# A change to a kernel

A Trainium2 kernel in raw Bass. Each change is traced through the code before it is run; then its result is given, and at the end why.

## The inputs

From the reference program:

~~~python
kernel_name = 'mk_seq_preln_d2_jaxref_r8_5be24e'
~~~

The reference program's inputs, by name, type and shape:

~~~text
L0_attn_hidden_states: float32 [4, 256, 512]
L0_attn_in_proj_w: float32 [18560, 512]
L0_attn_conv_w: float32 [10240, 1, 4]
L0_attn_conv_b: float32 [10240]
L0_attn_dt_bias: float32 [128]
L0_attn_A_log: float32 [128]
L0_attn_D: float32 [128]
L0_attn_norm_w: float32 [8192]
L0_attn_out_proj_w: float32 [512, 8192]
L0_ffn_c1_w: float32 [16, 512]
L0_ffn_c2_w: float32 [1792, 16]
L0_ffn_w1: float32 [1792, 512]
L0_ffn_w2t: float32 [1792, 512]
L1_attn_Wq_c: float32 [192, 512]
L1_attn_bq_c: float32 [192]
L1_attn_Wq_up: float32 [6144, 192]
L1_attn_bq_up: float32 [6144]
L1_attn_Wkv_c: float32 [128, 512]
L1_attn_bkv_c: float32 [128]
L1_attn_Wkv_up: float32 [8192, 64]
L1_attn_bkv_up: float32 [8192]
L1_attn_Wo: float32 [512, 128]
L1_attn_bo: float32 [512]
L1_ffn_weight: float32 [512, 512]
L1_ffn_bias: float32 [512]
L1_ffn_centroids: float32 [64, 512]
L1_ffn_assignments: int32 [512]
~~~

## The kernel

This version passes the check below. Parts that the changes do not touch are left out, as marked.

~~~python
from contextlib import ExitStack
import concourse.bass as bass
from concourse import mybir
ALU = mybir.AluOpType
ACT = mybir.ActivationFunctionType
F32 = mybir.dt.float32
BF16 = mybir.dt.bfloat16
F32R = mybir.dt.float32r
I32 = mybir.dt.int32
AX_X = mybir.AxisListType.X
P = 128
D = 512
KD = D // P
TOK = 1024
NB, SEQ = 4, 256
CH = 128
NU = TOK // CH
# ... lines 18 to 20 left out
TPG = INTER0 // G0 // P
NT = G0 * TPG
PPG = TPG // 2
BPG = TPG + 1
NBLK = G0 * BPG
EPS = 1e-5
F1, SP1 = 1792, 32
# ... lines 28 to 33 stand in the diff
NV = 2 * NB * NPAIR
QROWS = QL - P + 1
QB = QL - P
NC = 64
A, B, C, E, Y0, Y1, T, S = range(8)
XB, GB, LB, YB = 0, 2, 4, 6
BCAT = 4
# ... lines 41 to 43 left out
WO_TO = ((A, C, E, T), (Y0, Y1, T, S))
class Link:
    def __init__(self, eng, sem):
        self.eng, self.sem, self.at, self.n = eng, sem, 0, 0
    def __call__(self, ins):
        self.n += 1
        ins.then_inc(self.sem, 1)
        self.eng.wait_ge(self.sem, self.at + self.n)
def bass_layers(nc, d, out):
    with ExitStack() as ctx:
# ... lines 54 to 57 left out
        PS = ctx.enter_context(nc.psum_tensor("PS", [P, 8, 512], F32))
        x = sb("x", [P, KD, TOK])
        sq = sb("sq", [P, KD, TOK])
        xnh = sb("xnh", [P, KD, TOK], F32R)
        xnl = sb("xnl", [P, KD, TOK], F32R)
# ... lines 63 to 65 left out
        zl = sb("zl", [P, 2, TOK], F32R)
        woh = sb("woh", [P, 2, D], F32R)
        wol = sb("wol", [P, 2, D], F32R)
        cst = sb("cst", [P, 4 * P + SP1 + 8])
        identF, causal, onesD, ones = (cst[:, n * P:(n + 1) * P] for n in range(4))
        rev = cst[:, 4 * P:4 * P + SP1]
        epsc = cst[:, 4 * P + SP1:4 * P + SP1 + 1]
        identB = sb("identB", [P, P], BF16)
        ARW = 25960
        arena = sb("arena", [P, ARW])
        class Room:
            def __init__(self):
                self.at = 0
            def __call__(self, *shape, dt=F32):
# ... lines 80 to 83 left out
                v = arena[:, self.at:self.at + words]
                self.at += words
                assert self.at <= ARW, self.at
# ... lines 87 to 101 left out
        dtT = r(NU, H0)
        aT = r(NU, H0)
# ... lines 104 to 107 left out
        early = r.at
# ... lines 109 to 112 left out
        xdt = r(NU, P)
# ... lines 114 to 116 left out
        r2.at = early
# ... lines 118 to 124 left out
        xn = r(KD, TOK)
        sdn = r(TOK)
        LNW = r.at
        r = Room()
        r.at = LNW
        c1 = r(KD, P)
        c2 = r(F1)
        low_rows = r(1)
        mx = r(2, 2 * QF // SP1)
        eq = r(2, 2 * QF, dt=BF16)
        eqT = r(2, FT1 // 2, P, dt=BF16)
        ahead = r(P, dt=BF16)
# ... lines 137 to 143 stand in the diff
        r.at = LNW
        w_qc = r(KD, QL)
        w_kvc = r(KD, P)
        projected = r.at
        bq = r(2)
        bkv = r(1)
        bv = r(NH)
# ... lines 151 to 159 left out
        assert r.at <= chosen
        r.at = chosen
# ... lines 162 to 164 left out
        rounded_off = r.at
        osum = r(TOK)
        lasting = r.at
        kvT = r(NU, KVL)
        w_v = r(2, DV)
        qcAh, qcBh, kvh = (xnh[:, n] for n in range(3))
        qcAl, qcBl, kvl = (xnl[:, n] for n in range(3))
        lABh, lABl = (v.rearrange("p a (n c) -> p a n c", n=4) for v in (woh, wol))
        wvh, wvl = lABl[:, :, 1], lABl[:, :, 3]
        oTh, oTl = xnh[:, 3], xnl[:, 3]
        qh, ql = (zh, wh), (zl, wl)
        pr = r(4, 2, SEQ)
# ... lines 177 to 180 left out
        pT = r(4, 2, SEQ)
        r = Room()
        r.at = LNW
# ... lines 184 to 187 left out
        assert r.at <= projected
        r.at = chosen
# ... lines 190 to 192 left out
        assert r.at <= rounded_off
        r.at = lasting
        lg = r(HALF)
        es = r(NU, NC)
        cmx = r(NU)
        csum = r(NU)
        hit = r(NU, NC)
        qsel = r(NU)
        diag = r(NU, P)
# ... lines 202 to 204 left out
        w_dh, w_dl = (v.rearrange("p a b -> p (a b)").rearrange("p (k d) -> p k d", k=KD) for v in (zh, zl))
        dn = r(KD, TOK)
        s = {n: sem("s_" + n) for n in (
            "cst_in x_in0 x_in1 first_in prm_in x1 ln_h ln_l w_in whi wlo wo_in wohi wolo zhi zlo x2 x3 x4 x4p ln_mean ln_m ln_mw ln_rc ln_rw ln_xc ln_sq ln_var ln_sd ln_xn link "
# ... lines 209 to 211 left out
            "f_in c2_in c1_set c2_r c1_ps t1h t1 in_ps mx eq eqT_ps eqT first_ps mT w_f0 w_f1 h_ps hs hs_h hs_l fw1h fw1l fw2h fw2l f_out "
# ... lines 213 to 218 left out
        def half(h):
            return slice(h * HALF, (h + 1) * HALF)
        def col(n):
            return slice(n * P, (n + 1) * P)
        def chunk(h, c):
            return slice(h * HALF + c * P, h * HALF + (c + 1) * P)
        def in_chunks(v):
            return v.rearrange("p k (c t) -> p k c t", t=P)
        def wide_row(first, at):
# ... lines 228 to 233 stand in the diff
            return v.rearrange("p (b t) -> p b t", t=SEQ)
        FREED = {"act": "sqd", "dve": "used yv", "pool": "ssq zlo"}
        decay = nc.dram_tensor("decay", [H0, TOK], F32).ap()
        woh_last, wol_last = (v[:, 1].rearrange("p (a c) -> p a c", a=2) for v in (wh, wl))
        def both(v):
            return v.rearrange("p (q t) -> p q t", q=2)
        def pair_of(bank):
# ... lines 241 to 257 left out
        def _(sp):
# ... lines 259 to 272 left out
            def rows(k, tile):
                sp.dma_start(rowB[:, 2 * k:2 * k + 2], decay[2 * tile:2 * tile + 2].unsqueeze(0).to_broadcast([P, 2, TOK]))\
# ... lines 275 to 302 left out
            for n in range(4):
                sp.dma_start(c2[32 * n:32 * n + RANK], d["c2"]).then_inc(s["c2_in"], 16)
            for n in range(4):
                sp.dma_start(c1[:, :, 32 * n:32 * n + RANK], d["c1"]).then_inc(s["f_in"], 16)
            def heads_load(i):
                k = i % 2
                sp.dma_start(w_h[:, k, :, 0:QL], d["w_h"][i][:, :, 0:QL]).then_inc(s[f"w_h{k}"], 16)
                sp.dma_start(w_h[:, k, :, QL:], d["w_h"][i][:, :, P:HW]).then_inc(s[f"w_h{k}"], 16)
# ... lines 311 to 329 stand in the diff
                if 2 <= i < NPAIR:
                    sp.wait_ge(s["cb_l"], 2 * i - 2)
                    sp.wait_ge(s["qb"], i - 1)
                    heads_load(i)
                if i:
                    if i > 2:
                        sp.wait_ge(s["wvl"], i - 2)
# ... lines 337 to 347 left out
        def _(po):
            freed_first(po, "pool")
            nc.gpsimd.memset(sumsq, 0.0).then_inc(s["ssz"], 1)
            po.wait_ge(s["ssz"], 1)
            po.wait_ge(s["ln_var"], 2)
            nc.gpsimd.memset(sq[:, :, :], 0.0).then_inc(s["sq_set"], 1)
            def low(order):
                po.wait_ge(s["whi"], order + 1)
                k = (order + 1) % 2
                nc.gpsimd.tensor_tensor(wl[:, k], w_raw, wh[:, k].bitcast(F32), ALU.subtract).then_inc(s["wlo"], 1)
            def from_end(t, k):
                po.wait_ge(s[f"rows{k}"], 16 * (t // 2) + 16)
                end = rowB[:, 2 * k:2 * k + 2].rearrange("p h (b t) -> p b t h", t=SEQ)[:, :, CH - 1]
                nc.gpsimd.tensor_tensor(fromend[:, k], end, aT[:, 0::2, 2 * t:2 * t + 2], ALU.subtract).then_inc(s["fromend"], 1)
            def squares(t):
                po.wait_ge(s["sqd"], t + 2)
                po.wait_ge(s["ssq"], t + 1)
                nc.gpsimd.tensor_tensor(sumsq, sumsq, ysq, ALU.add).then_inc(s["ssq"], 1)
            def z_low(t, k):
                po.wait_ge(s["zhi"], t + 1)
                nc.gpsimd.tensor_tensor(zl[:, k], zt[:, k], zh[:, k].bitcast(F32), ALU.subtract).then_inc(s["zlo"], 1)
            def wo_low(q, low=wol[:, :, :], high=woh[:, :, :]):
                po.wait_ge(s["wohi"], q + 1)
                nc.gpsimd.tensor_tensor(low, wo_raw, high.bitcast(F32), ALU.subtract)\
# ... lines 372 to 391 left out
            po.wait_ge(s["ln_l"], 2)
# ... lines 393 to 395 left out
            po.wait_ge(s["dt_sb"], 3)
            groups(group)
            for n in range(2 * KD):
                h, m = divmod(n, KD)
                if n == 0:
                    po.wait_ge(s["rows0"], 16 * (NT // 2) + 16)
                if m == 0:
                    po.wait_ge(s[f"x_in{h}"], 32)
                po.wait_ge(s["ol_m"], n + 1)
                nc.gpsimd.tensor_tensor(x[:, m, half(h)], x[:, m, half(h)], sq[:, m, half(h)], ALU.add).then_inc(s["x1"], 1)
# ... lines 406 to 419 stand in the diff
                nc.gpsimd.tensor_tensor(wl[:, k, c], w_f[:, k, c], wh[:, k, c].bitcast(F32), ALU.subtract)\
                    .then_inc(s[low], 1)
# ... lines 422 to 427 stand in the diff
                nc.gpsimd.tensor_tensor(wvl[:, k], w_v[:, k], wvh[:, k].bitcast(F32), ALU.subtract).then_inc(s["wvl"], 1)
            for i in range(NPAIR):
                po.wait_ge(s["cb_h"], i + 1)
                if i:
                    po.wait_ge(s["cb_l"], 2 * i)
                if i >= 2:
                    values_low(i - 2)
                k, R = i % 2, slice(QB, P)
                nc.gpsimd.tensor_tensor(lABl[:, k, 0::2], lAB[:, k, 0::2], lABh[:, k, 0::2].bitcast(F32), ALU.subtract)\
                    .then_inc(s["cb_l"], 1)
                po.wait_ge(s["cb_l"], 2 * i + 1)
                nc.gpsimd.tensor_tensor(lABh[R, k, 1::2], lAB[R, k, 1::2], lABh[R, k, 1::2].bitcast(F32), ALU.subtract)\
                    .then_inc(s["cb_l"], 1)
            po.wait_ge(s["cb_l"], 2 * NPAIR)
            for i in range(NPAIR - 2, NPAIR):
                values_low(i)
            for k in range(KD):
                po.wait_ge(s["wd_h"], k + 1)
                nc.gpsimd.tensor_tensor(w_dl[:, k], w_d[:, k], w_dh[:, k].bitcast(F32), ALU.subtract).then_inc(s["wd_l"], 1)
            po.wait_ge(s["ln_h"], 6)
            nc.gpsimd.tensor_tensor(xnl[:, :, half(1)], xn[:, :, half(1)], xnh[:, :, half(1)].bitcast(F32), ALU.subtract)\
                .then_inc(s["ln_l"], 1)
            for m in range(KD):
                po.wait_ge(s["dn_m"], m + 1)
                nc.gpsimd.tensor_tensor(x[:, m, half(0)], x[:, m, half(0)], dn[:, m, half(0)], ALU.add).then_inc(s["x4p"], 1)
        @block.tensor
        def _(pe):
            mm = nc.tensor.matmul
            filler = ones.bitcast(BF16)
            def busy(n, bank):
                for _ in range(n):
                    mm(PS[:, bank, 3 * P:], filler[:, 0:P], filler[:, 0:P], start=True, stop=True)
            def narrow(bank, at, ones_of, v, h):
                for k in range(v.shape[1]):
                    for c in range(4):
                        last = mm(PS[32 * c:32 * c + 32, bank, at:at + P], ones_of[:, 0:32], v[:, k, chunk(h, c)],
                                  start=(k == 0), stop=(k == v.shape[1] - 1))
                return last
            def widen(first, at, v):
                for c in range(4):
                    R = slice(32 * c, 32 * c + 1)
                    last = mm(PS[:, first + c, at:at + P], ones[R], v[R], start=True, stop=True)
                return last
            def widen_pair(j, v):
                for q in range(2):
                    c = 2 * q + j
                    R = slice(32 * c, 32 * c + 1)
                    last = mm(PS[:, T + q, col(j)], ones[R], v[R], start=True, stop=True)
# ... lines 476 to 487 left out
            def layernorm(n, ready, clear=None, sd=sdn):
# ... lines 489 to 500 left out
                busy(22, S)
# ... lines 502 to 509 left out
                pe.wait_ge(s["ln_xn"], 2 * n + 1)
                busy(60, B)
            def project(bank, w, h):
                for k in range(KD):
                    last = mm(PS[:, bank], w[:, k], xn[:, k, half(h)], start=(k == 0), stop=(k == KD - 1))
                return last
            def split(bank, terms, pause=None):
                for n, (ah, al, bh, bl) in enumerate(terms):
                    if pause and n == len(terms) - 1:
                        pause()
                    mm(PS[:, bank], ah, bh, start=(n == 0), stop=False)
                    mm(PS[:, bank], ah, bl, start=False, stop=False)
                    last = mm(PS[:, bank], al, bh, start=False, stop=(n == len(terms) - 1))
                return last
            def weigh_in(bank, k, part, h, pause=None):
                return split(bank, [(wh[:, k, col(part * KD + kk)], wl[:, k, col(part * KD + kk)],
                                     xnh[:, kk, half(h)], xnl[:, kk, half(h)]) for kk in range(KD)], pause)
# ... lines 527 to 531 left out
            for h in range(2):
                pe.wait_ge(s["ln_l"], h + 1)
# ... lines 534 to 538 left out
            def out_part(m, bank):
                for h in range(2):
                    last = split(bank + h, [(woh[:, kk, col(m)], wol[:, kk, col(m)], zh[:, kk, half(h)], zl[:, kk, half(h)])
# ... lines 542 to 646 left out
            for u in range(NU):
# ... lines 648 to 658 left out
            for h in range(2):
                busy(8 + 14 * h, LB + 1)
                pe.wait_ge(s["sqd"], NT + 1 + h)
                for k, v in enumerate((sumsq, ysq)):
                    for c in range(4):
                        last = mm(PS[32 * c:32 * c + 32, LB + h, col(2)], ones[:, 0:32], v[:, chunk(h, c)], start=(k == 0), stop=(k == 1))
# ... lines 665 to 667 left out
            def last_part(n):
                h, m = divmod(n, KD)
# ... lines 670 to 678 left out
                split(XB + n % KD, [(woh_last[:, kk, col(m)], wol_last[:, kk, col(m)], zh[:, kk, half(h)], zl[:, kk, half(h)])
                                    for kk in range(2)]).then_inc(s["ol_ps"], 1)
            def c1_part(h, bank, ks):
                for k in ks:
                    last = mm(PS[:, bank], c1[:, k], xn[:, k, half(h)], start=(k == 0), stop=(k == KD - 1))
                if k == KD - 1:
                    last.then_inc(s["c1_ps"], 1)
            def in_part(v):
                u, q = divmod(v, 2)
# ... lines 688 to 697 stand in the diff
            pe.wait_ge(s["yv"], NT + 2)
            for h in range(2):
                last = widen(LB, h * P, sd[:, col(h)])
            last.then_inc(s["rows_w"], 1)
            for n in range(1, 7):
                last_part(n)
            pe.wait_ge(s["x1"], KD)
# ... lines 705 to 712 left out
            busy(20, S)
            pe.wait_ge(s["x1"], 2 * KD)
            mean(1, 1)
            busy(10, S)
# ... lines 717 to 723 left out
            busy(20, S)
            pe.wait_ge(s["f_in"], 16 * 4)
            pe.wait_ge(s["ln_xn"], 3)
# ... lines 727 to 732 left out
            pe.wait_ge(s["ln_xn"], 4)
            c1_part(1, Y0, range(2))
            def turn_part(v):
                pe.wait_ge(s["eq"], v + 1)
                if v >= 2:
                    pe.wait_ge(s["eqT"], v - 1)
                for n in range(FT1 // 2):
                    last = nc.tensor.transpose(PS[:, T + v % 2].bitcast(BF16)[:, col(n)], eq[:, v % 2, col(n)], identB[:, :])
                last.then_inc(s["eqT_ps"], 1)
            def first_part(v):
                pe.wait_ge(s["eqT"], v + 1)
                if v:
                    pe.wait_ge(s["mT"], v)
                else:
                    pe.wait_ge(s["t1"], 3)
                for bank, blocks in ((Y0, slice(0, 4)), (Y1, slice(4, FT1 // 2))):
                    n = (blocks.stop - blocks.start) * P
                    last = mm(PS[:, bank, 0:n], ahead, eqT[:, v % 2, blocks], start=True, stop=True)
                last.then_inc(s["first_ps"], 1)
            def hidden(n, pause=None):
                pe.wait_ge(s["fw1l"], n + 1)
# ... lines 754 to 787 stand in the diff
                if n == FT1 + 3:
                    pe.wait_ge(s["ln_m"], 5)
                    widen_pair(0, sdn[:, col(0)]).then_inc(s["rows_w"], 1)
                if n == FT1 + 4:
                    pe.wait_ge(s["rows_w"], 2)
                    widen_pair(1, sdn[:, col(0)]).then_inc(s["ln_mw"], 1)
                if n == FT1 + 6:
                    pe.wait_ge(s["ln_sq"], 5)
                    narrow(T, 2 * P, onesD, sq, 0).then_inc(s["ln_var"], 1)
                if n == FT1 + 9:
                    pe.wait_ge(s["ln_rc"], 5)
                    widen_pair(0, sdn[:, col(2)]).then_inc(s["rows_w"], 1)
# ... lines 800 to 806 stand in the diff
                for k in range(KD):
                    for n in range(2):
                        last = mm(PS[n * QB:(n + 1) * QB, bank], w_qc[:, k, P:QL], xn[:, k, half(h)], start=(k == 0), stop=(k == KD - 1))
                last.then_inc(s["qc_ps"], 1)
            def latent_kv(h, bank):
                project(bank, w_kvc, h).then_inc(s["qc_ps"], 1)
            def keys_turned():
                pe.wait_ge(s["qc"], 6)
                for u in range(NU):
                    last = nc.tensor.transpose(PS[:, S, u * KVL:(u + 1) * KVL], kv[0:KVL, col(u)], identF[0:KVL, 0:KVL])
                last.then_inc(s["qc_ps"], 1)
            def fold(i):
# ... lines 819 to 823 left out
                for n in range(4):
                    last = mm(PS[:, B, SEQ + n * KVL:SEQ + (n + 1) * KVL], w[:, n // 2, col(n % 2)], w[:, n // 2, 2 * P + 1:],
# ... lines 826 to 828 left out
                if i == 0:
                    pe.wait_ge(s["a_in"], 16 * 11)
                    mm(PS[KVL:, B, KVL:KVL + NH], bias_rows, identF[0:NH, 0:NH], start=True, stop=True).then_inc(s["qb_ps"], 1)
                last.then_inc(s["cb_ps"], 1)
            def fold_bias(i, at):
                w = w_h[:, i % 2]
                for hh in range(2):
                    last = mm(PS[0:KVL, B, at + hh:at + hh + 1], w[:, hh, 2 * P + 1:], w[:, hh, 2 * P:2 * P + 1], start=True, stop=True)
                last.then_inc(s["qb_ps"], 1)
            def query(i, j):
                h, hh = divmod(j, 2)
# ... lines 840 to 846 left out
                R = slice(0, QB)
# ... lines 848 to 851 left out
                mm(to, lABh[:, k, a], qcAh[:, half(h)], start=True, stop=False)
                mm(to, lABh[:, k, a], qcAl[:, half(h)], start=False, stop=False)
                mm(to, lABl[:, k, a], qcAh[:, half(h)], start=False, stop=False)
                mm(to, lABh[:, k, b], qcBh[:, half(h)], start=False, stop=False)
                mm(to, lABh[:, k, b], qcBl[:, half(h)], start=False, stop=True).then_inc(s["q_ps"], 1)
            def scores(w):
                i, v = divmod(w, 2 * NB)
                b, hh = divmod(v, 2)
# ... lines 860 to 867 left out
                for q in range(2):
                    to, c, keys = PS[:, C + w % 2, q * SEQ:(q + 1) * SEQ], col(2 * b + q), slice(b * SEQ, (b + 1) * SEQ)
                    mm(to, qh[i % 2][:, hh, c], kvh[:, keys], start=True, stop=False)
                    mm(to, qh[i % 2][:, hh, c], kvl[:, keys], start=False, stop=False)
                    last = mm(to, ql[i % 2][:, hh, c], kvh[:, keys], start=False, stop=True)
                last.then_inc(s["s_ps"], 1)
            def turn_p(w):
# ... lines 875 to 879 left out
                for kt in range(2):
                    for q in range(2):
                        last = nc.tensor.transpose(PS[:, T + w % 2, kt * SEQ + q * P:kt * SEQ + (q + 1) * P],
                                                   pr[:, w % 4, q, col(kt)], identF)
                last.then_inc(s["pT_ps"], 1)
            def values(g, i, v):
# ... lines 886 to 891 left out
                elif v == fold_step(i) + 2 and i + 2 < NPAIR:
                    pe.wait_ge(s["cb"], i + 3)
                    fold_bias(i + 2, SEQ)
# ... lines 895 to 898 left out
                for kt in range(2):
                    for hh in range(2):
                        last = mm(PS[hh * KVL:(hh + 1) * KVL, B, 0:SEQ], kvT[:, 2 * b + kt], pT[:, (2 * g + hh) % 4, kt],
                                  start=(kt == 0), stop=(kt == 1))
                last.then_inc(s["pv_ps"], 1)
            def sum_up(i, h):
# ... lines 905 to 907 left out
                mm(PS[:, Y0 + h], wvh[:, k], oTh[:, half(h)], start=(i == 0), stop=False)
                mm(PS[:, Y0 + h], wvl[:, k], oTh[:, half(h)], start=False, stop=False)
                mm(PS[:, Y0 + h], wvh[:, k], oTl[:, half(h)], start=False, stop=(i == NPAIR - 1)).then_inc(s["wv_ps"], 1)
            def project_out(h):
# ... lines 912 to 916 left out
                for m in range(KD):
                    mm(PS[:, WO_TO[h][m]], w_oT[:, col(m)], osum[:, half(h)], start=True, stop=True).then_inc(s["wo_ps"], 1)
            fold(0)
            pe.wait_ge(s["a_in"], 16 * 11)
            pe.wait_ge(s["ln_xn"], 5)
# ... lines 922 to 933 left out
            pe.wait_ge(s["ln_xn"], 6)
# ... lines 935 to 965 left out
            def dense(m, h):
# ... lines 967 to 973 left out
                pe.wait_ge(s["ln_l"], 5 + h)
# ... lines 975 to 1005 left out
            pe.wait_ge(s["ln_xn"], 7)
# ... lines 1007 to 1013 left out
            pe.wait_ge(s["ln_xn"], 8)
# ... lines 1015 to 1034 left out
        def _(ac):
            act = nc.scalar.activation
            freed_first(ac, "act")
            def mean(n, h, bank, at=P, sd=sdn):
                ac.wait_ge(s["ln_mean"], 2 * n + h + 1)
                act(sd[:, col(h)], PS[:, bank, at:at + P], ACT.Copy).then_inc(s["ln_m"], 1)
# ... lines 1041 to 1043 left out
            def root(n, h, bank, at=P, sd=sdn):
                ac.wait_ge(s["ln_var"], 2 * n + h + 1)
                act(sd[:, col(2 + h)], PS[:, bank, at:at + P], ACT.Sqrt, bias=epsc).then_inc(s["ln_sd"], 1)
# ... lines 1047 to 1056 left out
            for h in range(2):
                ac.wait_ge(s["ln_xn"], h + 1)
                act(xnh[:, :, half(h)], xn0[:, :, half(h)], ACT.Copy).then_inc(s["ln_h"], 1)
            def high(order):
                k = (order + 1) % 2
                ac.wait_ge(s["w_in"], 16 * order + 16)
                act(wh[:, k], w_raw, ACT.Copy).then_inc(s["whi"], 1)
# ... lines 1064 to 1089 left out
            def z_high(t, k):
                ac.wait_ge(s["zd"], t + 1)
                act(zh[:, k], zt[:, k], ACT.Copy).then_inc(s["zhi"], 1)
# ... lines 1093 to 1109 left out
            def wo_high(q, high=woh[:, :, :]):
                ac.wait_ge(s["wo_in"], 16 * q + 16)
                act(high, wo_raw, ACT.Copy).then_inc(s["wohi"], 1)
# ... lines 1113 to 1185 left out
            for q in range(2):
                ac.wait_ge(s["dt_T"], q + 1)
                act(dtT[:, 4 * q:4 * q + 4], PS[:, YB + q].rearrange("p (u h) -> p u h", u=4), ACT.Copy).then_inc(s["dt_sb"], 1)
# ... lines 1189 to 1191 left out
            act(aT.rearrange("p (q u) h -> p q (u h)", q=2), pair_of(YB), ACT.Copy).then_inc(s["dt_sb"], 1)
# ... lines 1193 to 1204 left out
            def last_high(h):
                ac.wait_ge(s["o_ps"], 2 * NT - 4)
                ac.wait_ge(s["zd"], NT + h)
                act(zh[:, 1, half(h)], zt[:, 1, half(h)], ACT.Copy).then_inc(s["zhi"], 1)
# ... lines 1209 to 1211 left out
            def t1_high(h, bank):
                ac.wait_ge(s["c1_ps"], h + 1)
                act(t1h[:, half(h)], PS[:, bank], ACT.Copy).then_inc(s["t1h"], 1)
# ... lines 1215 to 1227 left out
            def turned_part(v):
                ac.wait_ge(s["eqT_ps"], v + 1)
                if v >= 2:
                    ac.wait_ge(s["first_ps"], v - 1)
                act(eqT[:, v % 2], PS[:, T + v % 2].bitcast(BF16)[:, 0:F1 // 2].rearrange("p (c t) -> p c t", t=P), ACT.Copy)\
                    .then_inc(s["eqT"], 1)
            def mask_part(v):
                u, q = divmod(v, 2)
                ac.wait_ge(s["first_ps"], v + 1)
                act(maskT[:, q * FT1 // 2:(q + 1) * FT1 // 2, col(u)],
                    PS[:, Y0:Y0 + 2].rearrange("p q (c t) -> p (q c) t", t=P)[:, 0:FT1 // 2], ACT.Relu).then_inc(s["mT"], 1)
            def rounded(n, part, done):
                k, c = n % 2, slice(part * KD * P, (part + 1) * KD * P)
                ac.wait_ge(s[f"w_f{k}"], 16 * (n // 2) + 16)
# ... lines 1242 to 1274 stand in the diff
                    square(2, 0)
                if n == FT1 + 7:
                    root(2, 0, T, 2 * P)
            def latent_A(h, bank):
                ac.wait_ge(s["qc_ps"], 3 * h + 1)
                act(qcA[:, half(h)], PS[:, bank], ACT.Identity, bias=bq[:, 0:1]).then_inc(s["qc"], 1)
                ac.wait_ge(s["qc"], 3 * h + 1)
                act(qcAh[:, half(h)], qcA[:, half(h)], ACT.Copy).then_inc(s["qc_h"], 1)
            def latent_B(h, bank):
# ... lines 1284 to 1286 left out
                act(qcBh[:, half(h)], qcB[:, half(h)], ACT.Copy).then_inc(s["qc_h"], 1)
            def latent_kv(h, bank):
# ... lines 1289 to 1291 left out
                act(kvh[:, half(h)], kv[:, half(h)], ACT.Copy).then_inc(s["qc_h"], 1)
            def fold(i):
# ... lines 1294 to 1297 left out
                act(lAB[:, k, :, 0:KVL], PS[:, B, SEQ:].rearrange("p (n c) -> p n c", n=4), ACT.Copy).then_inc(s["cb"], 1)
                ac.wait_ge(s["cb"], i + 1)
                ac.wait_ge(s[f"w_h{k}"], 80 * (i // 2) + 80)
                act(lABh[:, k], lAB[:, k], ACT.Copy).then_inc(s["cb_h"], 1)
                if i < 2:
                    fold_bias(i, 0)
            def fold_bias(i, at):
                ac.wait_ge(s["qb_ps"], i + 2)
                if i == 0:
                    act(biasT[KVL:], PS[KVL:, B, KVL:KVL + NH], ACT.Copy)
                act(biasT[0:KVL, i::NPAIR], PS[0:KVL, B, at:at + 2], ACT.Copy).then_inc(s["qb"], 1)
            def values_high(i):
# ... lines 1310 to 1313 left out
                act(wvh[:, k], w_v[:, k], ACT.Copy).then_inc(s["wvh"], 1)
            def query(i, j):
                h, hh = divmod(j, 2)
# ... lines 1317 to 1320 left out
            def exp(w):
# ... lines 1322 to 1324 left out
                for q in range(2):
                    last = act(pr[:, w % 4, q], PS[:, C + w % 2, q * SEQ:(q + 1) * SEQ], ACT.Exp,
# ... lines 1327 to 1329 left out
            def copy(w):
# ... lines 1331 to 1333 left out
                act(pT[:, w % 4], PS[:, T + w % 2].rearrange("p (a b) -> p a b", a=2), ACT.Copy).then_inc(s["pT"], 1)
            def value(g):
                i, b = divmod(g, NB)
# ... lines 1337 to 1339 left out
                act(oTh[:, b * SEQ:(b + 1) * SEQ], PS[:, B, 0:SEQ], ACT.Copy).then_inc(s["oT"], 1)
            def dense_high(k):
                ac.wait_ge(s["s_ps"], 2 * NB * (NPAIR - 1))
                ac.wait_ge(s["d_in"], 16 * 5)
                act(w_dh[:, k], w_d[:, k], ACT.Copy).then_inc(s["wd_h"], 1)
# ... lines 1345 to 1356 left out
            for w in range(0, NV + 6, 2):
                i, v = divmod(w, 2 * NB)
# ... lines 1359 to 1362 left out
                if w == 2:
                    ac.wait_ge(s["qc_ps"], 7)
                    act(kvT, PS[:, S].rearrange("p (u c) -> p u c", u=NU), ACT.Copy).then_inc(s["qc"], 1)
# ... lines 1366 to 1369 left out
                elif v == fold_step(i) + 2 and i + 2 < NPAIR:
                    fold_bias(i + 2, SEQ)
# ... lines 1372 to 1383 left out
                if w == 0:
                    latent_B(1, Y1)
                    latent_kv(1, S)
# ... lines 1387 to 1391 left out
            def logits(h):
                ac.wait_ge(s["ct_ps"], 2 * h + 1)
                act(lg[:, h * SEQ:(h + 1) * SEQ], PS[:, A, h * SEQ:(h + 1) * SEQ], ACT.Copy).then_inc(s["ct_sb"], 1)
# ... lines 1395 to 1402 left out
            def high_half(h):
                ac.wait_ge(s["ln_xn"], 7 + h)
                act(xnh[:, :, half(h)], xn[:, :, half(h)], ACT.Copy).then_inc(s["ln_h"], 1)
# ... lines 1406 to 1418 left out
            act(qrow, PS[:, C], ACT.Copy).then_inc(s["ct_e"], 1)
        @block.vector
        def _(ve):
            V = nc.vector
            freed_first(ve, "dve")
            tt, ts, stt = V.tensor_tensor, V.tensor_scalar, V.scalar_tensor_tensor
            link = Link(ve, s["link"])
            def across(v, shape):
                return v.to_broadcast(list(shape))
# ... lines 1428 to 1431 left out
            def inverse(n, h, sd=sdn):
                ve.wait_ge(s["ln_sd"], 2 * n + h + 1)
                V.reciprocal(sd[:, col(2 + h)], sd[:, col(2 + h)]).then_inc(s["ln_rc"], 1)
            def scaled(n, h, xn=xn):
                ve.wait_ge(s["ln_rw"], 2 * n + h + 1)
                tt(in_chunks(xn[:, :, half(h)]), in_chunks(xn[:, :, half(h)]), wide_row(4 * h, 0), ALU.mult)\
                    .then_inc(s["ln_xn"], 1)
# ... lines 1439 to 1446 left out
            V.memset(ones, 1.0).then_inc(s["dt_set"], 1)
# ... lines 1448 to 1452 left out
            V.tensor_copy(wh[:, 0, w0], w_dt).then_inc(s["dt_set"], 1)
            ve.wait_ge(s["dt_set"], 2)
            tt(wl[:, 0, w0], w_dt, wh[:, 0, w0].bitcast(F32), ALU.subtract).then_inc(s["dt_set"], 1)
            layernorm(0, xn0, sd)
            for h in range(2):
                ve.wait_ge(s["ln_h"], h + 1)
                tt(xnl[:, :, half(h)], xn0[:, :, half(h)], xnh[:, :, half(h)].bitcast(F32), ALU.subtract)\
                    .then_inc(s["ln_l"], 1)
# ... lines 1461 to 1478 left out
            tt(dtv, dtv, dtl, ALU.add).then_inc(s["dt_dt"], 1)
# ... lines 1480 to 1507 left out
            def turned(t):
                ve.wait_ge(s["T_ps"], t + 1)
                tt(xdt.rearrange("p u (h c) -> p u h c", h=2), pair_of(YB).rearrange("p q (u h c) -> p (q u) h c", u=4, h=2),
                   across(dtT[:, :, bass.ds(2 * t, 2)].unsqueeze(3), (P, NU, 2, HP)), ALU.mult).then_inc(s["xdt"], 1)
            def weigh(t, hh, bank=LB):
                ve.wait_ge(s["exps"], 3 * t + hh + 1)
                by = GT[:, t // TPG % 2]
                if hh < 2:
                    tt(both(ring[:, hh]), pair_of(bank), both(by[:, 0:TOK]), ALU.mult).then_inc(s["used"], 1)
# ... lines 1517 to 1520 left out
            def out_sum(m, bank, count):
                ve.wait_ge(s["o_ps"], count)
                tt(both(sq[:, m]), both(sq[:, m]), pair_of(bank), ALU.add).then_inc(s["oacc"], 1)
            def diagonal(g, bank):
                ve.wait_ge(s["G_ps"], 2 * g + 1)
                tt(GT[:, g % 2, 0:TOK].rearrange("p (u t) -> p u t", u=NU), pair_of(bank).rearrange("p q (u t) -> p (q u) t", u=4),
                   across(causal.unsqueeze(1), (P, NU, P)), ALU.mult).then_inc(s["gtm"], 1)
            def beside(g):
                ve.wait_ge(s["G_ps"], 2 * g + 2)
                V.tensor_copy(GT[:, g % 2, TOK:], PS[:, GB]).then_inc(s["gtm"], 1)
# ... lines 1531 to 1613 left out
            def last_low(h):
                ve.wait_ge(s["zhi"], NT + h)
                tt(zl[:, 1, half(h)], zt[:, 1, half(h)], zh[:, 1, half(h)].bitcast(F32), ALU.subtract).then_inc(s["z_last"], 1)
            def last_inverse(h):
                ve.wait_ge(s["f0_sd"], h + 1)
                V.reciprocal(sd[:, col(h)], sd[:, col(h)]).then_inc(s["f0_rc"], 1)
            def last_sum(n):
                h, m = divmod(n, KD)
                o = sq[:, m, half(h)]
                ve.wait_ge(s["ol_ps"], n + 1)
                tt(o, o, PS[:, XB + n % KD], ALU.add).then_inc(s["ol_x"], 1)
# ... lines 1625 to 1628 left out
                tt(o, o, PS[:, LB:LB + 4, col(h)], ALU.mult).then_inc(s["ol_m"], 1)
            def t1_sum(h, bank):
                if h == 0:
                    ve.wait_ge(s["c2_r"], 1)
                ve.wait_ge(s["t1h"], h + 1)
                stt(t1[:, half(h)], t1h[:, half(h)].bitcast(F32), low_rows, PS[:, bank], ALU.mult, ALU.add).then_inc(s["t1"], 1)
# ... lines 1635 to 1647 left out
            for n in range(4):
                V.memset(low_rows[32 * n:32 * n + 32], -float(n % 2))
            link(V.memset(ahead, 0.0))
            for b in range(4):
                R = slice(32 * b, 32 * b + SP1)
                last = stt(ahead[R, R], identF[R, R], 2.0, causal[R, R], ALU.mult, ALU.subtract)
            last.then_inc(s["t1"], 1)
            inverse(1, 0)
            scaled(1, 0)
            inverse(1, 1)
# ... lines 1658 to 1664 stand in the diff
                ve.wait_ge(s["in_ps"], v + 1)
                scores = PS[:, 2 * q:2 * q + 2, 0:QF].rearrange("p b (g i) -> p b g i", i=SP1)
                top = mx[:, q].rearrange("p (b g) -> p b g", b=2)
                V.tensor_reduce(top, scores, AX_X, ALU.max).then_inc(s["mx"], 1)
                ve.wait_ge(s["mx"], v + 1)
                if v >= 2:
# ... lines 1671 to 1681 stand in the diff
            def second_sum(h):
                ve.wait_ge(s["f_out"], FT1 * h + FT1)
# ... lines 1684 to 1689 stand in the diff
                    ve.wait_ge(s["ln_mw"], 5)
                    tt(in_pairs(xn[:, :, half(0)]), in_pairs(x[:, :, half(0)]), paired_row(), ALU.subtract).then_inc(s["ln_xc"], 1)
                if n == FT1 + 8:
                    inverse(2, 0)
                if n == FT1 + 11:
                    ve.wait_ge(s["ln_rw"], 5)
                    tt(in_pairs(xn[:, :, half(0)]), in_pairs(xn[:, :, half(0)]), paired_row(), ALU.mult).then_inc(s["ln_xn"], 1)
            second_sum(1)
            ve.wait_ge(s["x2"], 2)
            def latent_low(n, h):
                dst, src, high = ((qcAl, qcA, qcAh), (qcBl, qcB, qcBh), (kvl, kv, kvh))[n]
                ve.wait_ge(s["qc_h"], 3 * h + n + 1)
                tt(dst[:, half(h)], src[:, half(h)], high[:, half(h)].bitcast(F32), ALU.subtract).then_inc(s["qc_l"], 1)
            la = link
            def query(i, j):
                h, hh = divmod(j, 2)
                ve.wait_ge(s["qp"], 4 * i + j + 1)
                stt(ql[i % 2][:, hh, half(h)], PS[:, query_bank(i, j)], biasT[:, hh * NPAIR + i:hh * NPAIR + i + 1],
                    qh[i % 2][:, hh, half(h)].bitcast(F32), ALU.add, ALU.subtract).then_inc(s["ql"], 1)
            def value_low(g):
                i, b = divmod(g, NB)
                to = slice(b * SEQ, (b + 1) * SEQ)
# ... lines 1712 to 1714 left out
                tt(oTl[:, to], PS[:, B, 0:SEQ], oTh[:, to].bitcast(F32), ALU.subtract).then_inc(s["oT_l"], 1)
            def top(w):
                ve.wait_ge(s["s_ps"], w + 1)
                la(V.tensor_reduce(mxv[:, w % 4], PS[:, C + w % 2].rearrange("p (q t) -> p q t", q=2), AX_X, ALU.max))
                ts(nmx[:, w % 4], mxv[:, w % 4], -float(DN + DR) ** -0.5, None, ALU.mult).then_inc(s["nmx"], 1)
            def norm(w):
                ve.wait_ge(s["p_e"], w + 1)
                la(V.reciprocal(rinv[:, w % 4], rs[:, w % 4]))
                tt(pr[:, w % 4], pr[:, w % 4], across(rinv[:, w % 4].unsqueeze(2), (P, 2, SEQ)), ALU.mult)\
                    .then_inc(s["p_n"], 1)
            link(V.reduce_sum(bvs, bv, AX_X))
# ... lines 1726 to 1733 left out
            for w in range(NV + 5):
                if w < NV:
                    top(w)
# ... lines 1737 to 1760 left out
            link(V.tensor_copy(asf[0:NC], asg[0:NC]))
            ts(oneh[0:NC], asf[0:NC], iop[0:NC], None, ALU.is_equal).then_inc(s["csel"], 1)
# ... lines 1763 to 1769 left out
            ve.wait_ge(s["ln_h"], 5)
            tt(xnl[:, :, half(0)], xn[:, :, half(0)], xnh[:, :, half(0)].bitcast(F32), ALU.subtract).then_inc(s["ln_l"], 1)
# ... lines 1772 to 1774 left out
            logits = PS[:, B].rearrange("p (u c) -> p u c", u=NU)
            link(V.tensor_reduce(cmx, logits, AX_X, ALU.max))
            tt(es, logits, across(cmx.unsqueeze(2), (P, NU, NC)), ALU.subtract).then_inc(s["ct_mx"], 1)
            ve.wait_ge(s["ct_e"], 1)
            link(V.reduce_sum(csum, es, AX_X))
            link(ts(csum, csum, 0.01, None, ALU.mult))
            tt(hit, es, across(csum.unsqueeze(2), (P, NU, NC)), ALU.is_gt).then_inc(s["hit"], 1)
            ve.wait_ge(s["hit"], 1)
            link(V.tensor_reduce(qsel, hit, AX_X, ALU.max))
            tt(diag, across(identF.unsqueeze(1), (P, NU, P)), across(qsel.unsqueeze(2), (P, NU, P)), ALU.mult)\
# ... lines 1785 to 1788 left out
            link(V.tensor_copy(rsel, PS[:, A, 0:KD]))
# ... lines 1790 to 1834 left out
    L["w_f"] = c(np.concatenate([tiles(f("L0_ffn_w1")).reshape(FT1, P, KD * P), f("L0_ffn_w2t").reshape(FT1, P, D)], 2))
# ... lines 1836 to 1872 left out
~~~

## The check

Each version is built for the chip and then run in the instruction-level simulator with its race detector on. The run must end, and the outputs must be finite and agree with the reference within bounds. A version can fail by a data race, a semaphore race, a deadlock, NaN or inf, wrong values, a read of memory that it has not written, or a refusal by the build. The simulator fills memory that was never written with NaN and refuses most reads of bytes that still belong to an earlier tile. The race detector takes semaphore waits and drains, with what follows from them, as order. Queue order serves between TensorE's matmuls and transposes, except in the row-tile case below; on another engine it does not order a compute instruction's write after an earlier compute instruction's read, whatever the distance. It also counts as data races, when nothing orders them, two engines on one PSUM bank and 32-partition quadrant, reads included; two matmuls from different row tiles of one tiling mode into one bank and quadrant; and two Pool instructions in which different Q7 cores both read or both write the same 16 partitions, the cores being counted from each operand's start partition. A wait on an engine's compute instruction covers its earlier compute instructions. Most reads of SBUF or PSUM bytes last written under another tensor's name are refused, padding included.

## Change 1, to the kernel above

~~~diff
--- before.py
+++ after.py
@@ -28,6 +28,7 @@
 FT1 = F1 // P
 QF = F1 // 4
 NF = 2 * FT1
+NPC = FT1 // 2 * NU // 2
 RANK = 16
 NH, QL, KVL, DN, DR, DV = 32, 192, 64, 128, 64, 128
 NPAIR = NH // 2
@@ -137,7 +138,7 @@
         chosen = r.at
         maskT = r(FT1, TOK, dt=BF16)
         t1, t1h = zh[:, 0], zh[:, 1]
-        c2r = zl.rearrange("p k t -> p (k t)")[:, 0:F1]
+        c2r = [v.rearrange("p k t -> p (k t)")[:, 0:F1 // 2] for v in (woh, wol)]
         w_f = r(2, KD * P + D)
         hs = r(2, HALF)
         r = Room()
@@ -228,6 +229,8 @@
             return PS[:, first:first + 4, at:at + P].unsqueeze(1).to_broadcast([P, KD, 4, P])
         def in_pairs(v):
             return v.rearrange("p k (q t) -> p k q t", t=2 * P)
+        def piece(j):
+            return j // 4, NU // 2 + j % 4
         def paired_row():
             return PS[:, T:T + 2, 0:2 * P].unsqueeze(1).to_broadcast([P, KD, 2, 2 * P])
         def seqs(v):
@@ -311,19 +314,23 @@
                 sp.dma_start(lAB[:, k, 0::2, KVL:], d["w_h"][i][:, :, HW:]).then_inc(s[f"w_h{k}"], 16)
                 for n in range(2):
                     sp.dma_start(lAB[n * QB:(n + 1) * QB, k, 1::2, KVL:], d["w_hB"][i][0:QB]).then_inc(s[f"w_h{k}"], 16)
-            for n in range(NF):
-                if n >= 2:
-                    sp.wait_ge(s["fw2l"], n - 1)
-                sp.dma_start(w_f[:, n % 2], d["w_f"][n % FT1]).then_inc(s[f"w_f{n % 2}"], 16)
+            for m in range(NF):
+                if m >= 2:
+                    sp.wait_ge(s["fw2l"], m - 1)
+                sp.dma_start(w_f[:, m % 2], d["w_f"][m % FT1]).then_inc(s[f"w_f{m % 2}"], 16)
+                n = m
                 if n == 5:
-                    sp.wait_ge(s["mT"], 2 * NU)
+                    sp.wait_ge(s["c1_ps"], 2)
+                    sp.wait_ge(s["c2_r"], 3)
                     for dst, name in ((w_qc, "w_qc"), (w_kvc, "w_kvc"), (bq, "bq"), (bkv, "bkv"), (bv, "bv"), (bo, "bo"), (w_oT, "w_oT")):
                         sp.dma_start(dst, d[name]).then_inc(s["a_in"], 16)
+                if n == FT1 + 3:
+                    sp.wait_ge(s["mT"], NU + NPC)
                     for n in range(2):
                         sp.dma_start(bqB[n * QB:(n + 1) * QB], d["bq"][0:QB]).then_inc(s["a_in"], 16)
                         sp.dma_start(bias_rows[n * NPAIR:(n + 1) * NPAIR], d["w_hB"][:, QB, n]).then_inc(s["a_in"], 16)
-                if n in (6, 7):
-                    heads_load(n - 6)
+                    for i in range(2):
+                        heads_load(i)
             sp.wait_ge(s["x2"], 2)
             for i in range(NPAIR + 1):
                 k = i % 2
@@ -406,14 +413,18 @@
             nc.gpsimd.memset(c2, 0.0)
             nc.gpsimd.memset(c1, 0.0).then_inc(s["c1_set"], 1)
             po.wait_ge(s["c2_in"], 16 * 4)
-            nc.gpsimd.tensor_copy(c2r, c2).then_inc(s["c2_r"], 1)
+            for n in range(2):
+                last = nc.gpsimd.tensor_copy(c2r[n], c2[:, n * F1 // 2:(n + 1) * F1 // 2])
+            last.then_inc(s["c2_r"], 1)
             po.wait_ge(s["c2_r"], 1)
             R = slice(HP, P)
-            nc.gpsimd.tensor_tensor(c2r[R], c2[R], c2r[R].bitcast(F32), ALU.subtract).then_inc(s["c2_r"], 1)
-            for h in range(2):
-                po.wait_ge(s["ln_h"], h + 3)
-                nc.gpsimd.tensor_tensor(xnl[:, :, half(h)], xn[:, :, half(h)], xnh[:, :, half(h)].bitcast(F32), ALU.subtract)\
-                    .then_inc(s["ln_l"], 1)
+            for n in range(2):
+                nc.gpsimd.tensor_tensor(c2r[n][R], c2[R, n * F1 // 2:(n + 1) * F1 // 2], c2r[n][R].bitcast(F32), ALU.subtract)\
+                    .then_inc(s["c2_r"], 1)
+            po.wait_ge(s["c2_r"], 3)
+            po.wait_ge(s["ln_h"], 3)
+            nc.gpsimd.tensor_tensor(xnl[:, :, half(0)], xn[:, :, half(0)], xnh[:, :, half(0)].bitcast(F32), ALU.subtract)\
+                .then_inc(s["ln_l"], 1)
             def rest(n, part, high, low):
                 k, c = n % 2, slice(part * KD * P, (part + 1) * KD * P)
                 po.wait_ge(s[high], n + 1)
@@ -422,6 +433,12 @@
             for n in range(NF):
                 rest(n, 0, "fw1h", "fw1l")
                 rest(n, 1, "fw2h", "fw2l")
+                if 4 <= n < 4 + KD:
+                    po.wait_ge(s["ln_h"], 4)
+                    k = n - 4
+                    last = nc.gpsimd.tensor_tensor(xnl[:, k, half(1)], xn[:, k, half(1)], xnh[:, k, half(1)].bitcast(F32), ALU.subtract)
+                    if k == KD - 1:
+                        last.then_inc(s["ln_l"], 1)
             def values_low(i):
                 k = i % 2
                 po.wait_ge(s["wvh"], i + 1)
@@ -688,10 +705,10 @@
                 if v >= 2:
                     pe.wait_ge(s["eq"], v - 1)
                 if v in (0, NU):
-                    pe.wait_ge(s["c2_r"], 2)
+                    pe.wait_ge(s["c2_r"], 3)
                     pe.wait_ge(s["t1"], 2 + v // NU)
-                for n in range(2 * q, 2 * q + 2):
-                    last = mm(PS[:, n, 0:QF], t1[:, col(u)], c2r[:, n * QF:(n + 1) * QF], start=True, stop=True)
+                for n in range(2):
+                    last = mm(PS[:, 2 * q + n, 0:QF], t1[:, col(u)], c2r[q][:, n * QF:(n + 1) * QF], start=True, stop=True)
                 last.then_inc(s["in_ps"], 1)
             last_part(0)
             pe.wait_ge(s["f0_rc"], 2)
@@ -754,34 +771,61 @@
                 if n >= 2:
                     pe.wait_ge(s["hs"], n - 1)
                 weigh_in(A + n % 2, n % 2, 0, n // FT1, pause).then_inc(s["h_ps"], 1)
-            def down(n):
+            def down(n, pause=None):
                 k, at = n % 2, n % FT1
                 pe.wait_ge(s["fw2l"], n + 1)
                 pe.wait_ge(s["hs_l"], n + 1)
                 if n == FT1:
                     pe.wait_ge(s["x2"], 1)
                 for m in range(KD):
+                    if pause and m == KD // 2:
+                        pause()
                     for e, (w, v) in enumerate(((wh, zh), (wh, zl), (wl, zh))):
                         last = mm(PS[:, C + m], w[:, k, col(KD + m)], v[:, k, 0:HALF], start=(at == 0 and e == 0),
                                   stop=(at == FT1 - 1 and e == 2))
                 last.then_inc(s["f_out"], 1)
-            for v in range(2 * NU):
-                if v == 2 * NU - 1:
-                    pe.wait_ge(s["ln_l"], 4)
+            def step(j):
+                if j == 0:
+                    pe.wait_ge(s["eqT"], NU)
+                    pe.wait_ge(s["t1"], 3)
+                if j < NPC:
+                    f, u = piece(j)
+                    pe.wait_ge(s["eq"], NU + j)
+                    for n in range(2):
+                        q, at = divmod(2 * f + n, FT1 // 2)
+                        last = mm(PS[:, T, col(n)], t1[:, col(u)], c2r[q][:, col(at)], start=True, stop=True)
+                    last.then_inc(s["in_ps"], 1)
+                if 2 <= j < NPC + 2:
+                    pe.wait_ge(s["eqT"], NU + j - 1)
+                    pe.wait_ge(s["mT"], NU + j - 2)
+                    mm(PS[:, S, SEQ:], ahead, eqT[:, j % 2, 0:2], start=True, stop=True).then_inc(s["first_ps"], 1)
+                if 1 <= j < NPC + 1:
+                    pe.wait_ge(s["eq"], NU + j)
+                    pe.wait_ge(s["eqT"], NU + j - 1)
+                    for n in range(2):
+                        last = nc.tensor.transpose(PS[:, S].bitcast(BF16)[:, col(n)], eq[:, (j - 1) % 2, col(n)], identB[:, :])
+                    last.then_inc(s["eqT_ps"], 1)
+            for v in range(NU):
+                if v == NU - 1:
+                    pe.wait_ge(s["ln_l"], 3)
                     hidden(0)
                 turn_part(v)
-                if v + 2 < 2 * NU:
+                if v + 2 < NU:
                     in_part(v + 2)
                 if v == 0:
                     c1_part(1, Y0, range(2, KD))
                 if v:
                     first_part(v - 1)
-            hidden(1, lambda: first_part(2 * NU - 1))
+            hidden(1, lambda: first_part(NU - 1))
             for n in range(NF):
+                if n + 1 == FT1:
+                    pe.wait_ge(s["ln_l"], 4)
                 if 0 < n < NF - 1:
                     hidden(n + 1)
+                if 3 * n < NPC + 2:
+                    step(3 * n)
                 if n == 0:
-                    pe.wait_ge(s["mT"], 2 * NU)
+                    pe.wait_ge(s["mT"], NU)
                 if n == FT1 + 1:
                     pe.wait_ge(s["x2"], 1)
                     narrow(T, 2 * P, onesD, x, 0).then_inc(s["ln_mean"], 1)
@@ -800,7 +844,11 @@
                 if n == FT1 + 10:
                     pe.wait_ge(s["rows_w"], 3)
                     widen_pair(1, sdn[:, col(2)]).then_inc(s["ln_rw"], 1)
-                down(n)
+                if 3 * n < NPC + 2:
+                    down(n, lambda: step(3 * n + 1))
+                    step(3 * n + 2)
+                else:
+                    down(n)
             def latent_A(h, bank):
                 project(bank, w_qc[:, :, 0:P], h).then_inc(s["qc_ps"], 1)
             def latent_B(h, bank):
@@ -1242,33 +1290,53 @@
                 if n >= 2:
                     ac.wait_ge(s[done], n - 1)
                 act(wh[:, k, c], w_f[:, k, c], ACT.Copy).then_inc(s["fw2h" if part else "fw1h"], 1)
-            for v in range(2 * NU):
+            def high_half(h):
+                ac.wait_ge(s["ln_xn"], h + 3)
+                act(xnh[:, :, half(h)], xn[:, :, half(h)], ACT.Copy).then_inc(s["ln_h"], 1)
+            def step(j):
+                if 1 <= j < NPC + 1:
+                    ac.wait_ge(s["eqT_ps"], NU + j)
+                    if j >= 3:
+                        ac.wait_ge(s["first_ps"], NU + j - 2)
+                    act(eqT[:, (j - 1) % 2, 0:2], PS[:, S].bitcast(BF16)[:, 0:SEQ].rearrange("p (c t) -> p c t", t=P), ACT.Copy)\
+                        .then_inc(s["eqT"], 1)
+                if 2 <= j < NPC + 2:
+                    f, u = piece(j - 2)
+                    ac.wait_ge(s["first_ps"], NU + j - 1)
+                    act(maskT[:, 2 * f:2 * f + 2, col(u)], PS[:, S, SEQ:].rearrange("p (c t) -> p c t", t=P), ACT.Relu)\
+                        .then_inc(s["mT"], 1)
+            for v in range(NU):
                 turned_part(v)
                 if v == 0:
                     t1_high(1, Y0)
                 if v:
                     mask_part(v - 1)
-                if v in (4, 8):
-                    h = v // 4 - 1
-                    ac.wait_ge(s["ln_xn"], h + 3)
-                    act(xnh[:, :, half(h)], xn[:, :, half(h)], ACT.Copy).then_inc(s["ln_h"], 1)
-                if v in (10, 12):
-                    rounded(v // 2 - 5, 0, "h_ps")
-                    rounded(v // 2 - 5, 1, "f_out")
+                if v == 1:
+                    high_half(0)
+                if v in (3, 5):
+                    rounded(v // 2 - 1, 0, "h_ps")
+                    rounded(v // 2 - 1, 1, "f_out")
             def gate_high(n):
                 ac.wait_ge(s["hs"], n + 1)
                 if n >= 2:
                     ac.wait_ge(s["f_out"], n - 1)
                 act(zh[:, n % 2, 0:HALF], hs[:, n % 2], ACT.Copy).then_inc(s["hs_h"], 1)
             gate_high(0)
-            mask_part(2 * NU - 1)
+            mask_part(NU - 1)
             for n in range(NF):
                 if 1 <= n < NF - 1:
                     rounded(n + 1, 0, "h_ps")
                 if n:
                     gate_high(n)
+                if n and 3 * n - 1 < NPC + 2:
+                    step(3 * n - 1)
+                if n == 2:
+                    high_half(1)
                 if 1 <= n < NF - 1:
                     rounded(n + 1, 1, "f_out")
+                if 3 * n < NPC + 2:
+                    step(3 * n)
+                    step(3 * n + 1)
                 if n == FT1 + 2:
                     mean(2, 0, T, 2 * P)
                 if n == FT1 + 5:
@@ -1658,7 +1726,7 @@
             scaled(1, 1)
             t1_sum(0, A)
             shape = (P, 2, QF // SP1, SP1)
-            for v in range(2 * NU):
+            for v in range(NU):
                 q = v % 2
                 if v == 2:
                     t1_sum(1, Y0)
@@ -1671,11 +1739,21 @@
                     ve.wait_ge(s["eqT_ps"], v - 1)
                 tt(eq[:, q].rearrange("p (b g i) -> p b g i", b=2, i=SP1), scores, across(top.unsqueeze(3), shape),
                    ALU.is_equal).then_inc(s["eq"], 1)
+            def step(j):
+                scores = PS[:, T, 0:SEQ].rearrange("p (g i) -> p g i", i=SP1)
+                top = mx[:, j % 2, 0:SEQ // SP1]
+                ve.wait_ge(s["in_ps"], NU + j + 1)
+                V.tensor_reduce(top, scores, AX_X, ALU.max).then_inc(s["mx"], 1)
+                ve.wait_ge(s["mx"], NU + j + 1)
+                ve.wait_ge(s["eqT_ps"], NU + max(j - 1, 0))
+                tt(eq[:, j % 2, 0:SEQ].rearrange("p (g i) -> p g i", i=SP1), scores, across(top.unsqueeze(2), (P, SEQ // SP1, SP1)),
+                   ALU.is_equal).then_inc(s["eq"], 1)
             def gate(n):
                 k, h = n % 2, n // FT1
                 ve.wait_ge(s["h_ps"], n + 1)
                 if n >= 2:
                     ve.wait_ge(s["hs_l"], n - 1)
+                ve.wait_ge(s["mT"], NU + (n - FT1) // 2 * 4 + 4 if h else NU if n > FT1 // 2 else NU - 1)
                 stt(hs[:, k], PS[:, A + k], 0.0, maskT[:, n % FT1, half(h)], ALU.max, ALU.mult).then_inc(s["hs"], 1)
                 ve.wait_ge(s["hs_h"], n + 1)
                 tt(zl[:, k, 0:HALF], hs[:, k], zh[:, k, 0:HALF].bitcast(F32), ALU.subtract).then_inc(s["hs_l"], 1)
@@ -1684,6 +1762,9 @@
                 tt(x[:, :, half(h)], x[:, :, half(h)], PS[:, C:C + KD], ALU.add).then_inc(s["x2"], 1)
             for n in range(NF):
                 gate(n)
+                for j in range(3 * n - 3, 3 * n):
+                    if 0 <= j < NPC:
+                        step(j)
                 if n == FT1:
                     second_sum(0)
                 if n == FT1 + 4:
~~~

### Trace

1. The hunks in the diff's order.
 - Constant: `NPC = FT1 // 2 * NU // 2` is 7*8//2 = 28, with FT1 = 14, NU = 8, NF = 28.
 - `c2r` moves from `zl` to two views of `woh` and `wol`, 896 columns each.
 - `piece(j)` gives (j//4, 4 + j%4): a block pair and a token tile.
 - SP: the `w_f` loop, the `a_in` loads split 7 + 4, and both `heads_load` calls moved to n = 17. The waits on `mT` change.
 - Pool: `c2r` in two pieces (`c2_r` reaches 3). `xnl` half 0 comes before the loop and half 1 in four pieces at n = 4..7 (`ln_l`).
 - PE: `in_part` uses `c2r[q]`. The mask loop is cut to 8 trips, and `step(j)` goes into the FFN loop on banks T and S, with `down` taking a pause.
 - ACT: `high_half`, `step`, `rounded` earlier, and `step` calls in the FFN loop.
 - DVE: mask loop cut to 8, new `step`, a `mT` wait in `gate`, and steps after each gate.

2. Is the new home of `c2r` still in use? `woh` and `wol` are read by `out_part` on PE, before `last_part`. Pool reaches `tensor_copy(c2r[n], ...)` after its loop waiting `ol_m` up to 8, which follows `ol_ps` from `last_part`, later on PE. A wait on that instruction covers the earlier PE reads. The next writer is `act(lABh...)` in ACT's `fold`, behind `cb_ps` from PE's `fold(0)`, after every step on PE. The bytes are written and read under the same tensors. Sizes: q = 1, n = 1 ends at 896, equal to F1//2.

3. Pool partitions: the copies start at partition 0 and the subtracts at 64, so different cores serve partitions 64-127. `po.wait_ge(s["c2_r"], 1)` stands between them, and `po.wait_ge(s["c2_r"], 3)` before the `xnl` work. The two subtracts share one mapping.

4. Does `gate_high` spoil `t1`, which is `zh[:, 0]`? It writes columns 0:512 of `zh[:, k]`. The pieces read `t1[:, col(u)]` for u = 4..7, columns 512..1023. The u = 0..3 reads are `in_part` 0..7, all issued on PE before `hidden(0)`, whose `h_ps` leads to `hs` and then to `gate_high(0)`. Disjoint or ordered.

5. SP: `n = m` and then an inner `for n in range(2)` hides n, but no later line of that trip tests it. The loads at 5 wait `c1_ps` 2 and `c2_r` 3, so `c1` and `c2` are free. Whether `bo` and `w_oT` lie wholly in those 2304 words depends on declarations left out. `heads_load` comes after `mT` >= 36, the last piece. `a_in` still totals 11 increments, matching the wait for 16*11.

6. `ln_l`: half 0 raises it to 3, awaited before `hidden(0)`. Half 1 raises it to 4 once, at n = 7, and PE awaits 4 at n = 13, before `hidden(14)`. Pool's wait for `ln_h` 4 needs ACT's `high_half(1)` at ACT trip 2. Pool's n = 4 comes later than that in the chain, so the wait itself adds no cycle.

7. Counts after the first phase: `in_part`, DVE's loop, `turn_part` and `turned_part` ran for v = 0..7, so `in_ps` = 8, `eq` = 8, `eqT_ps` = 8, `eqT` = 8. `mask_part(7)` gives `mT` = 8, after `first_part(7)` in the pause of `hidden(1)`. Then `h_ps` = 2. `t1` = 3 came from `t1_sum(1, Y0)` at v = 2.

8. Banks: `step(0)` on PE waits `eqT` >= 8, so ACT has finished reading T and S. `down` writes banks 2..5 and trip 0 waits `mT` >= 8, so Y0 and Y1 are read. The later `narrow(T, ...)` at n = 15 follows `step(28)`, which waits `eq` >= 36. No conflict appears here.

9. Now the first trip of the FFN loops, engine by engine.
 - PE n = 0: `step(0)` waits `eq` >= 8, met, and issues two matmuls into T; `in_ps` = 9. `down(0)` waits `fw2l` >= 1 and `hs_l` >= 1, and in its pause runs `step(1)`.
 - DVE n = 0: `gate(0)`, with `mT` >= 7 met, gives `hs` = 1, waits `hs_h` >= 1 and gives `hs_l` = 1. Then `range(3 * n - 3, 3 * n)` is -3..-1, so nothing runs.
 - ACT before its loop: `gate_high(0)` gives `hs_h` = 1 and `mask_part(7)` follows. At n = 0, `rounded` and `gate_high` are skipped. `step(0)` is empty, since neither 1 <= 0 nor 2 <= 0 holds. Then `step(1)` runs.

10. What meets ACT's `step(1)`? Its first line is `ac.wait_ge(s["eqT_ps"], NU + j)`, that is 9. The ninth `eqT_ps` is PE's transpose in `step(1)`, reached in the pause of `down(0)`. But with j = 1 PE first meets `pe.wait_ge(s["eq"], NU + j)`, 9. Nothing raises `eq` to 9 except DVE's `step(0)`.

11. When does DVE issue `step(0)`? At n = 1, j runs over 0, 1, 2, but only after `gate(n)` with n = 1. `gate(1)` waits `h_ps` >= 2 (met) and `mT` >= 7 (met), and gives `hs` = 2. It then does `ve.wait_ge(s["hs_h"], n + 1)`, that is 2.

12. Who raises `hs_h` to 2? `gate_high(1)`, called by ACT under `if n:` at n = 1, in program order after `step(3 * n + 1)` of n = 0, which is `step(1)`. ACT is stopped there by the wait of step 10.

13. The cycle is closed: ACT `step(1)` waits `eqT_ps` 9; PE `step(1)` waits `eq` 9; DVE `step(0)` stands behind `gate(1)`, which waits `hs_h` 2; ACT `gate_high(1)` stands behind ACT `step(1)`. Could a spare increment break it? `eq` is raised only in the eight-trip loop and in `step`; `eqT_ps` only in `turn_part` and PE's `step`; `hs_h` only in `gate_high`. Each stands at 8, 8 and 1. Each engine takes its waits in order, so none goes past.

14. The same shape would recur at a middle trip: with n = 4, ACT's `step(13)` needs DVE's `step(12)`, which follows `gate(5)`, needing `gate_high(5)` of ACT's next trip. Trip 0 already stops PE and ACT, so their later trips and the `FT1 + ...` layernorm pieces are never reached.

15. Weighing: the hidden placement of the early SP loads is only a possibility. The cycle over `hs_h`, `eqT_ps` and `eq` depends on no timing and is met at the first FFN trip, with no fault found before it. The forecast is that the run stops with PE, ACT and DVE waiting on one another.

Verdict before the run: it deadlocks (chance of passing: 3 in 100).

### Result

The version deadlocked.

~~~text
DeadlockException: Deadlock detected!
simulate(): machine quiescent with 24 timeline(s) still parked — deadlock:
  core 0 I-10279: parked on SemWait { wait: SyncWait { sync_type: semaphore, id: 193, ant_name: Some("s_eq"), wait_mode: sem_ge_imm, wait_value: Some(9), wait_reg: None }, receive_overhead_ns: 29 }
  core 0 I-1339: parked on SemWait { wait: SyncWait { sync_type: semaphore, id: 204, ant_name: Some("s_fw1h"), wait_mode: sem_ge_imm, wait_value: Some(3), wait_reg: None }, receive_overhead_ns: 35 }
[cut]
~~~

## Trying a fix

Steps 10 to 13 hold the fault: `s_eq` at 9 is PE's wait in `step(1)`, and `s_fw1h` at 3 is Pool's `rest(2, 0)`, behind ACT's stalled trip 0. Step 14's recurrence needs the same cure: each ACT `step(3 * n + 1)` must follow `gate_high(n + 1)`.

~~~diff
--- before.py
+++ after.py
@@ -1330,4 +1330,5 @@
                     gate_high(n)
                 if n and 3 * n - 1 < NPC + 2:
+                    step(3 * n - 2)
                     step(3 * n - 1)
                 if n == 2:
@@ -1337,5 +1338,4 @@
                 if 3 * n < NPC + 2:
                     step(3 * n)
-                    step(3 * n + 1)
                 if n == FT1 + 2:
                     mean(2, 0, T, 2 * P)
~~~

ACT now passes `gate_high(n + 1)` before needing that transpose, so DVE can run `step(3 * n)`. ACT still takes steps 0 to 29 in order: 27 falls in trip 9, 28 and 29 in trip 10. The traced T, S, `eq` and `eqT` reuse stays ordered. The main remaining risk is the early SP loads over areas whose declarations are left out, or another fault that the deadlock hid. Chance of passing: 85 in 100.

The patched version passed the check.

The run confirms that the cycle is gone, and the check found no second fault behind it; the version was not run on a chip. It cures the fault and keeps the change. ACT's `step(3 * n + 1)` moves one trip later, behind `gate_high(n + 1)`. That it "must follow `gate_high(n + 1)`" holds while DVE runs `step(3 * n)` after `gate(n + 1)`. By the printed waits, moving DVE's `step(3 * n)` ahead of `gate(n + 1)` would also open the cycle; that was not run.

## Why change 1 failed

The rule comes from the code: each engine takes its waits in program order, so an engine may not wait for a result that hangs on an increment which the same engine issues only after that wait. Before the change every `eq` came before the FFN loop. The Trainium skill's page on debugging hangs names an unsatisfiable set of waits as a cause of hangs, so a chip would hang too (not run).

The trace in hindsight. The forecast was right, and steps 9 to 13 decided it. Recounted: NPC = 28, and at n = 4 ACT's `step(13)` waits for `eqT_ps` 21, which needs DVE's `step(12)` behind `gate(5)`. Step 2's claim that ACT's `fold` is "behind `cb_ps`" rests on left-out lines. Step 2 is also wrong to name `act(lABh...)` as the next writer of both tensors: `lABh` is a view of `woh` alone. `wol`, which holds `c2r[1]`, is next written by Pool's `lABl` subtraction, behind `cb_h`, or by ACT's `values_high`, whose waits are left out. Step 5's doubt about `bo` and `w_oT` was not tested by the first run, which stopped earlier; the patched version passed with that SP code unchanged.

To carry over. When a pipeline is interleaved into a loop that already passes tokens between engines, write each engine's waits and increments in program order, for the first trip and for a middle one. Then check that no wait depends, through any chain of engines, on an increment that the waiting engine issues only later, in the same trip or a following one.
